# A change to a kernel

A Trainium2 kernel in raw Bass. Each change is traced through the code before it is run; then its result is given, and at the end why.

## The inputs

From the reference program:

~~~python
kernel_name = 'mk_cond_resid_d2_seqx_r8_4d8286'
_drawn_inputs = setup_inputs
def setup_inputs(seed: int=0):
    np.random.seed(seed)
    _w = jnp.asarray
    def _rec_inputs():
        import jax
        import jax.numpy as jnp
        _rk = jax.random.key(seed)
        x = -0.000125 + 0.9999 * jax.random.normal(jax.random.fold_in(_rk, 1), (64, 32, 512), jnp.float32)
        _lenS = 32 - jax.random.randint(jax.random.fold_in(_rk, 7), (64,), 0, max(1, 32 // 4) + 1, jnp.int32)
        _lenS2 = 32 - jax.random.randint(jax.random.fold_in(_rk, 8), (64,), 0, max(1, 32 // 4) + 1, jnp.int32)
        itok_B_3_7 = jax.random.randint(jax.random.fold_in(_rk, 11), (64,), 3, 8, jnp.int32)
        itok_B_0_15 = jax.random.randint(jax.random.fold_in(_rk, 12), (64,), 0, 16, jnp.int32)
        return (x, itok_B_3_7, itok_B_0_15)
    x, itok_B_3_7, itok_B_0_15 = _rec_inputs()
    def _L0_cond_setup():
        import jax, jax.numpy as jnp
        import numpy as np
        MAX_LORAS, OUT, IN = (8, 512, 512)
        B, S = (4, 256)
        key = jax.random.key(seed)
        k1, k2, k3 = jax.random.split(key, 3)
        x = jax.random.normal(k1, (B, S, IN), dtype=jnp.float32)
        weight = jax.random.normal(k2, (MAX_LORAS, OUT, IN), dtype=jnp.float32) * 0.02
        adapter_ids = jax.random.randint(k3, (B,), 0, MAX_LORAS, dtype=jnp.int32)
        return {'x': x, 'weight': weight, 'adapter_ids': adapter_ids}
    _L0_cond_all = _L0_cond_setup()
    _L0_cond_in = {k: v for k, v in _L0_cond_all.items() if k in ('weight',)}
    del _L0_cond_all
    def _L1_cond_setup():
        import jax, jax.numpy as jnp
        import numpy as np
        B, C, T = (64, 32, 512)
        S, D = (16, 32)
        key = jax.random.key(seed)
        k1, k2, k3 = jax.random.split(key, 3)
        x = jax.random.normal(k1, (B, C, T), dtype=jnp.float32)
        condition = jax.random.randint(k2, (B,), 0, S, dtype=jnp.int64)
        bound = float(np.sqrt(6.0 / C))
        weights = jax.random.uniform(k3, (S, C, D), dtype=jnp.float32, minval=-bound, maxval=bound)
        return {'x': x, 'condition': condition, 'weights': weights}
    _L1_cond_all = _L1_cond_setup()
    _L1_cond_in = {k: v for k, v in _L1_cond_all.items() if k in ('weights',)}
    del _L1_cond_all
    return {'x': x, 'itok_B_3_7': itok_B_3_7, 'itok_B_0_15': itok_B_0_15, 'L0_cond_weight': _L0_cond_in['weight'], 'L1_cond_weights': _L1_cond_in['weights']}
def setup_inputs(seed=0):
    import zlib
    import numpy as np
    out = dict(_drawn_inputs(seed))
    spreads = {}
    factors = {}
    for name, (base, spread) in spreads.items():
        noise = np.random.default_rng([zlib.crc32(name.encode()), seed]).standard_normal(out[name].shape)
        drawn = base * np.exp(spread * noise) if base else spread * noise
        out[name] = jnp.asarray(drawn.astype(out[name].dtype))
    for name, factor in factors.items():
        out[name] = (out[name] * factor).astype(out[name].dtype)
    return out
~~~

## The kernel

This version passes the check below. Lines that stand in the diff are not repeated here, as marked.

~~~python
from contextlib import ExitStack
import concourse.bass as bass
# ... lines 3 to 8 stand in the diff
ALU = mybir.AluOpType
AX = mybir.AxisListType
P = 128
BATCH, CH, STEPS = 64, 32, 512
ADAPTERS, CONDS = 8, 16
ROWS = BATCH * CH
SLOTS = P // CH
# ... lines 16 to 55 stand in the diff
        def sb(name, shape, dt=F32):
            return ctx.enter_context(nc.sbuf_tensor(name, shape, dt))
        def sem(name):
            return ctx.enter_context(nc.semaphore(name))
        w_raw = sb("w_raw", [P, RAW_BUFS, CHUNKS * STEPS])
        w_hi = sb("w_hi", [P, ADAPTERS, CHUNKS * STEPS], F32R)
        w_lo = sb("w_lo", [P, ADAPTERS, CHUNKS * STEPS], F32R)
        x_tile = sb("x_tile", [P, 2, STEPS])
        w1_rows = sb("w1_rows", [P, 2, CH])
        w1_eye = sb("w1_eye", [P, 2, CH])
        block = sb("block", [P, 2, P])
        u_hi = sb("u_hi", [P, 2, CHUNKS * P], F32R)
        u_lo = sb("u_lo", [P, 2, CHUNKS * P], F32R)
# ... lines 69 to 106 stand in the diff
        rows_zeroed = sem("rows_zeroed")
        table_step = sem("table_step")
# ... lines 109 to 115 stand in the diff
        eye_added = sem("eye_added")
        w_hi_ready = sem("w_hi_ready")
        w_split = sem("w_split")
        w1_eye_ready = sem("w1_eye_ready")
        block_ready = sem("block_ready")
        u_ready = sem("u_ready")
        u_hi_ready = sem("u_hi_ready")
        u_split = sem("u_split")
        z_ready = sem("z_ready")
        z_copied = sem("z_copied")
        z_stored = [sem(f"z_stored{i}") for i in range(2)]
        def const_of(start, width, rows=P):
            return cst[0:rows, start:start + width]
# ... lines 129 to 177 stand in the diff
                    w1_rows[:, t % 2, :], None, w1,
                    bass.IndirectOffsetOnAxis(ap=w1_index[:, t:t + 1], axis=0),
                    bounds_check=CONDS * CH - 1, oob_is_err=False).then_inc(w1_landed[t % 2], 16)
            def scatter(t):
                pool.wait_ge(z_copied, t + 1)
                nc.gpsimd.indirect_dma_start(
# ... lines 184 to 224 stand in the diff
                    z_out(t - 1, 1 - parity)
                u_high(t + 1, 1 - parity)
# ... lines 227 to 317 stand in the diff
                v.tensor_tensor(w1_eye[:, parity, :], w1_rows[:, parity, :], const_of(C_BLOCK, CH),
                                ALU.add).then_inc(w1_eye_ready, 1)
                dve.wait_ge(w1_eye_ready, t + 1)
                if not isinstance(t, int) or t >= 2:
                    dve.wait_ge(u_ready, t - 1)
                shape = [P, SLOTS, CH]
                v.tensor_tensor(block[:, parity, :].rearrange("p (j d) -> p j d", d=CH),
                                w1_eye[:, parity, :].unsqueeze(1).broadcast_to(shape),
                                const_of(C_MASK, SLOTS).unsqueeze(2).broadcast_to(shape),
                                ALU.mult).then_inc(block_ready, 1)
            def u_low(t, parity):
                dve.wait_ge(u_hi_ready, t + 1)
                if not isinstance(t, int) or t >= 2:
# ... lines 331 to 375 stand in the diff
                if not isinstance(t, int) or t >= 2:
                    pe.wait_ge(u_split, t - 1)
                for c in range(CHUNKS):
                    last = nc.tensor.matmul(u_ps[parity][:, c * P:(c + 1) * P],
# ... lines 380 to 408 stand in the diff
    x = np.ascontiguousarray(x)
    id0, id1 = np.asarray(itok_B_3_7), np.asarray(itok_B_0_15)
    ids = np.concatenate([id0[:, None], id1[:, None], np.broadcast_to(id0[None, :], (BATCH, BATCH))], axis=1)
    w0 = np.asarray(L0_cond_weight).transpose(0, 2, 1).reshape(ADAPTERS, CHUNKS, P, STEPS).transpose(0, 2, 1, 3)
    arrays = {
        "x": x.reshape(ROWS, STEPS),
        "ids": np.ascontiguousarray(ids),
        "w0": np.ascontiguousarray(w0).reshape(ADAPTERS, P, CHUNKS * STEPS),
        "w1": np.ascontiguousarray(np.asarray(L1_cond_weights).reshape(CONDS * CH, CH)),
        "const": constants(),
    }
    nc = bacc.Bacc("TRN2", target_bir_lowering=False, num_devices=1)
    args = {n: nc.dram_tensor(n, a.shape, mybir.dt.from_np(a.dtype), kind="ExternalInput").ap()
            for n, a in arrays.items()}
    out = nc.dram_tensor("out", (ROWS, STEPS), F32, kind="ExternalOutput").ap()
    build(nc, out=out, **args)
    done = run_bass_kernel_spmd(nc, [arrays], core_ids=[0])
    return done.results[0]["out"].reshape(BATCH, CH, STEPS)
~~~

## The check

Each version is built for the chip and then run in the instruction-level simulator with its race detector on. The run must end, and the outputs must be finite and agree with the reference within bounds. A version can fail by a data race, a semaphore race, a deadlock, NaN or inf, wrong values, a read of memory that it has not written, or a refusal by the build. The simulator fills memory that was never written with NaN and refuses most reads of bytes that still belong to an earlier tile.

## Change 1, to the kernel above

~~~diff
--- before.py
+++ after.py
@@ -3,6 +3,7 @@
 import numpy as np
 from concourse import mybir
 F32 = mybir.dt.float32
+BF16 = mybir.dt.bfloat16
 F32R = mybir.dt.float32r
 I32 = mybir.dt.int32
 U32 = mybir.dt.uint32
@@ -16,40 +17,30 @@
 CHUNKS = STEPS // P
 MIN_TILES = BATCH // SLOTS
 MAX_TILES = (BATCH + ADAPTERS * (SLOTS - 1)) // SLOTS
-PAIRS = MAX_TILES // 2
-MIN_PAIRS = MIN_TILES // 2
-LISTED = MAX_TILES + 2
 RAW_BUFS = 4
-C_IDENT = 0
-C_CHMASK = C_IDENT + P
-C_MASK = C_CHMASK + SLOTS
-C_XROW = C_MASK + SLOTS
+C_SLOT = 0
+C_BEFORE = C_SLOT + MAX_TILES * SLOTS
+C_XROW = C_BEFORE + BATCH
 C_WROW = C_XROW + 1
-C_BLOCK = C_WROW + 1
-C_SLOT = C_BLOCK + CH
-C_BATCH = C_SLOT + LISTED * SLOTS
-C_BEFORE = C_BATCH + P
-C_ONES = C_BEFORE + BATCH
-C_END = C_ONES + P
+C_IDENT = C_WROW + 1
+C_MASK = C_IDENT + P
+C_BLOCK = C_MASK + SLOTS
+C_END = C_BLOCK + CH
 M_USED = 0
 M_N_USED = M_USED + ADAPTERS
-M_N_PAIRS = M_N_USED + 1
-M_PLACE = M_N_PAIRS + 1
-M_END = M_PLACE + LISTED
+M_N_TILES = M_N_USED + 1
+M_PLACE = M_N_TILES + 1
+M_END = M_PLACE + MAX_TILES
 def constants():
     c = np.zeros((P, C_END), np.float32)
     row = np.arange(P)
-    c[:, C_IDENT:C_IDENT + P] = np.eye(P)
-    slot = row[:, None] // CH == np.arange(SLOTS)
-    c[:, C_CHMASK:C_CHMASK + SLOTS] = slot * CH
-    c[:, C_MASK:C_MASK + SLOTS] = slot
+    c[:, C_SLOT:C_BEFORE] = np.arange(MAX_TILES * SLOTS)
+    c[:, C_BEFORE:C_XROW] = np.arange(BATCH) < row[:, None]
     c[:, C_XROW] = ROWS + row % CH
     c[:, C_WROW] = row % CH
-    c[:, C_BLOCK:C_BLOCK + CH] = row[:, None] % CH == np.arange(CH)
-    c[:, C_SLOT:C_BATCH] = np.arange(LISTED * SLOTS)
-    c[:, C_BATCH:C_BEFORE] = row[:, None] - BATCH
-    c[:, C_BEFORE:C_ONES] = np.arange(BATCH) < row[:, None]
-    c[:, C_ONES:C_END] = 1.0
+    c[:, C_IDENT:C_MASK] = np.eye(P)
+    c[:, C_MASK:C_BLOCK] = row[:, None] // CH == np.arange(SLOTS)
+    c[:, C_BLOCK:C_END] = row[:, None] % CH == np.arange(CH)
     return c
 def build(nc, x, ids, w0, w1, const, out):
     with ExitStack() as ctx:
@@ -69,38 +60,37 @@
         z_tile = sb("z_tile", [P, 2, STEPS])
         cst = sb("cst", [P, C_END])
         idt = sb("idt", [BATCH, 2 + BATCH], I32)
-        idf = sb("idf", [BATCH, 2])
-        onehot = sb("onehot", [BATCH, ADAPTERS])
+        ones = sb("ones", [BATCH, P], BF16)
+        ones_row = sb("ones_row", [P, ADAPTERS])
+        onehot = sb("onehot", [BATCH, ADAPTERS], BF16)
+        below = sb("below", [BATCH, ADAPTERS])
         same_before = sb("same_before", [BATCH, BATCH])
         rank = sb("rank", [BATCH, 1])
-        id1_wide = sb("id1_wide", [BATCH, P])
-        tiles_i = sb("tiles_i", [P, ADAPTERS], I32)
-        tiles_s = sb("tiles_s", [P, ADAPTERS], I32)
-        tiles = sb("tiles", [P, ADAPTERS])
-        tiles_end = sb("tiles_end", [P, ADAPTERS])
-        tiles_from = sb("tiles_from", [P, ADAPTERS])
-        present = sb("present", [P, ADAPTERS])
-        places_end = sb("places_end", [P, ADAPTERS])
-        places = sb("places", [P, ADAPTERS])
-        named = sb("named", [P, ADAPTERS])
+        batch_at = sb("batch_at", [BATCH, SLOTS, P], BF16)
+        cond_at = sb("cond_at", [BATCH, SLOTS, P], BF16)
+        tiles = sb("tiles", [P, ADAPTERS], I32)
+        tiles_end = sb("tiles_end", [1, ADAPTERS])
+        present = sb("present", [1, ADAPTERS])
+        places_end = sb("places_end", [1, ADAPTERS])
+        named = sb("named", [1, ADAPTERS])
         at_place = sb("at_place", [1, ADAPTERS, ADAPTERS])
         base_terms = sb("base_terms", [BATCH, ADAPTERS])
         base = sb("base", [BATCH, 1])
-        in_slot = sb("in_slot", [BATCH, LISTED * SLOTS])
-        picked = sb("picked", [P, 2 * LISTED, SLOTS])
-        picked_sum = sb("picked_sum", [P, 2 * LISTED])
-        x_index = sb("x_index", [P, LISTED], U32)
-        w1_index = sb("w1_index", [P, LISTED], U32)
+        in_slot = sb("in_slot", [BATCH, MAX_TILES * SLOTS], BF16)
+        x_index = sb("x_index", [P, MAX_TILES], U32)
+        w1_index = sb("w1_index", [P, MAX_TILES], U32)
         last_tile = sb("last_tile", [1, 1])
-        tile_no = sb("tile_no", [1, LISTED])
-        ended = sb("ended", [1, LISTED, ADAPTERS])
-        half_i = sb("half_i", [1, 1], I32)
+        tile_no = sb("tile_no", [1, MAX_TILES])
+        ended = sb("ended", [1, MAX_TILES, ADAPTERS])
         meta = sb("meta", [1, M_END], I32)
         counts_ps = ctx.enter_context(nc.psum_tensor("counts_ps", [P, ADAPTERS], F32))
-        slots_ps = ctx.enter_context(nc.psum_tensor("slots_ps", [P, 2 * LISTED * SLOTS], F32))
+        batch_ps = ctx.enter_context(nc.psum_tensor("batch_ps", [P, MAX_TILES], F32))
+        cond_ps = ctx.enter_context(nc.psum_tensor("cond_ps", [P, MAX_TILES], F32))
         u_ps = [ctx.enter_context(nc.psum_tensor(f"u_ps{i}", [P, CHUNKS * P], F32)) for i in range(2)]
         z_ps = [ctx.enter_context(nc.psum_tensor(f"z_ps{i}", [P, STEPS], F32)) for i in range(2)]
         tables_landed = sem("tables_landed")
+        rest_landed = sem("rest_landed")
+        chunk_landed = [sem(f"chunk_landed{i}") for i in range(CHUNKS)]
         raw_landed = [sem(f"raw_landed{i}") for i in range(RAW_BUFS)]
         x_landed = [sem(f"x_landed{i}") for i in range(2)]
         w1_landed = [sem(f"w1_landed{i}") for i in range(2)]
@@ -109,7 +99,12 @@
         onehot_ready = sem("onehot_ready")
         counts_ready = sem("counts_ready")
         in_slot_ready = sem("in_slot_ready")
-        slots_ready = sem("slots_ready")
+        batch_ready = sem("batch_ready")
+        cond_ready = sem("cond_ready")
+        zeroed = sem("zeroed")
+        cond_zeroed = sem("cond_zeroed")
+        batch_at_ready = sem("batch_at_ready")
+        cond_at_ready = sem("cond_at_ready")
         used_ready = sem("used_ready")
         index_ready = sem("index_ready")
         meta_ready = sem("meta_ready")
@@ -129,49 +124,60 @@
         def entry(eng, at, largest, least=0):
             return eng.value_load(meta[0:1, at:at + 1] if isinstance(at, int) else meta[0:1, bass.ds(at, 1)],
                                   min_val=least, max_val=largest)
-        def optional_pairs(eng, n_pairs, pair, last=None):
-            def from_pair(i):
-                if i == PAIRS:
-                    if last:
-                        last(i)
-                    return
-                with eng.If(n_pairs > i):
-                    pair(i)
-                    from_pair(i + 1)
-                if last:
-                    with eng.Else():
-                        last(i)
-            from_pair(MIN_PAIRS)
-        SPLIT_PAIRS = (ADAPTERS - 2) // 2
+        SPLIT_TILES = ADAPTERS - 2
+        def split_count(k):
+            return CHUNKS + k
+        def slot_rows(at):
+            rows = at[:].rearrange("b j (i c) -> b (j i) c", c=CH)
+            return rows[:, 0:SLOTS * SLOTS:SLOTS + 1, :]
+        def loop_start(t):
+            assert t % 2 == 0
+            return t // 2
         prog = ctx.enter_context(nc.Block())
         @prog.sync
         def _(sp):
+            sp.dma_start(cst[:, 0:C_IDENT], const[:, 0:C_IDENT]).then_inc(tables_landed, 16)
             sp.dma_start(idt[:], ids).then_inc(tables_landed, 16)
-            sp.dma_start(cst[:], const).then_inc(tables_landed, 16)
+            sp.dma_start(cst[:, C_IDENT:C_END], const[:, C_IDENT:C_END]).then_inc(rest_landed, 16)
             sp.wait_ge(used_ready, 1)
+            which = entry(sp, M_USED, ADAPTERS - 1)
+            for c in range(CHUNKS):
+                sp.dma_start(w_raw[:, 0, c * STEPS:(c + 1) * STEPS],
+                             w0[bass.ds(which, 1), :, c * STEPS:(c + 1) * STEPS].rearrange("a p n -> p (a n)")
+                             ).then_inc(chunk_landed[c], 16)
+            sp.wait_ge(meta_ready, 1)
             n_used = entry(sp, M_N_USED, ADAPTERS, 1)
             def load_from(k):
                 with sp.If(n_used > k):
                     if k >= RAW_BUFS:
-                        sp.wait_ge(w_split, k - RAW_BUFS + 1)
+                        sp.wait_ge(w_split, split_count(k - RAW_BUFS))
+                    for parity in range(2):
+                        sp.wait_ge(x_landed[parity], 16 * ((k - parity) // 2 + 1))
                     which = entry(sp, M_USED + k, ADAPTERS - 1)
                     sp.dma_start(w_raw[:, k % RAW_BUFS, :],
                                  w0[bass.ds(which, 1)].rearrange("a p n -> p (a n)")
                                  ).then_inc(raw_landed[k % RAW_BUFS], 16)
                     if k + 1 < ADAPTERS:
                         load_from(k + 1)
-            load_from(0)
+            load_from(1)
         @prog.gpsimd
         def _(pool):
+            nc.gpsimd.memset(batch_at[:], 0.0).then_inc(zeroed, 1)
+            nc.gpsimd.memset(ones[:], 1.0)
+            pool.wait_ge(zeroed, 1)
+            nc.gpsimd.iota(slot_rows(batch_at), pattern=[[0, SLOTS], [0, CH]], base=-BATCH,
+                           channel_multiplier=1,
+                           allow_small_or_imprecise_dtypes=True).then_inc(batch_at_ready, 1)
             nc.gpsimd.memset(x_tile[:], 0.0).then_inc(rows_zeroed, 1)
             pool.wait_ge(rows_zeroed, 1)
-            def gather(t):
+            def gather_x(t):
                 if t >= 2:
                     pool.wait_ge(u_ready, t - 1)
                 nc.gpsimd.indirect_dma_start(
                     x_tile[:, t % 2, :], None, x,
                     bass.IndirectOffsetOnAxis(ap=x_index[:, t:t + 1], axis=0),
                     bounds_check=ROWS - 1, oob_is_err=False).then_inc(x_landed[t % 2], 16)
+            def gather_w1(t):
                 if t >= 2:
                     pool.wait_ge(w1_eye_ready, t - 1)
                 nc.gpsimd.indirect_dma_start(
@@ -184,41 +190,56 @@
                     out, bass.IndirectOffsetOnAxis(ap=x_index[:, t:t + 1], axis=0),
                     z_tile[:, t % 2, :], None,
                     bounds_check=ROWS - 1, oob_is_err=False).then_inc(z_stored[t % 2], 16)
-            def pair(i):
-                for t in (2 * i, 2 * i + 1):
-                    gather(t + 2)
-                    if t >= 1:
-                        scatter(t - 1)
+            def finish(tiles):
+                scatter(tiles - 2)
+                scatter(tiles - 1)
+                for parity in range(2):
+                    pool.wait_ge(z_stored[parity], 16 * ((tiles + 1 - parity) // 2))
+            def ahead(t):
+                gather_x(t + 2)
+                gather_w1(t + 2)
+                if t >= 1:
+                    scatter(t - 1)
+            def from_tile(t):
+                if t + 2 == MAX_TILES:
+                    scatter(t - 1)
+                    finish(MAX_TILES)
+                    return
+                with pool.If(n_tiles > t + 2):
+                    ahead(t)
+                    from_tile(t + 1)
+                with pool.Else():
+                    scatter(t - 1)
+                    finish(t + 2)
             pool.wait_ge(index_ready, 1)
-            gather(0)
-            gather(1)
-            for i in range(MIN_PAIRS):
-                pair(i)
+            gather_x(0)
+            pool.wait_ge(index_ready, 2)
+            gather_w1(0)
+            gather_x(1)
+            gather_w1(1)
+            for t in range(MIN_TILES - 2):
+                ahead(t)
             pool.wait_ge(meta_ready, 1)
-            n_pairs = entry(pool, M_N_PAIRS, PAIRS, MIN_PAIRS)
-            def last(i):
-                scatter(2 * i - 1)
-                for parity in range(2):
-                    pool.wait_ge(z_stored[parity], 16 * i)
-                    pool.wait_ge(x_landed[parity], 16 * (i + 1))
-                    pool.wait_ge(w1_landed[parity], 16 * (i + 1))
-            optional_pairs(pool, n_pairs, pair, last)
+            n_tiles = entry(pool, M_N_TILES, MAX_TILES, MIN_TILES)
+            from_tile(MIN_TILES - 2)
         @prog.scalar
         def _(act):
+            act.wait_ge(cond_zeroed, 1)
+            act.wait_ge(tables_landed, 32)
+            nc.scalar.copy(slot_rows(cond_at),
+                           idt[:, 1:2].unsqueeze(2).broadcast_to([BATCH, SLOTS, CH])).then_inc(cond_at_ready, 1)
             def weight_hi(k):
-                act.wait_ge(eye_added, k + 1)
+                act.wait_ge(eye_added, split_count(k))
                 nc.scalar.copy(w_hi[:, k, :], w_raw[:, k % RAW_BUFS, :]).then_inc(w_hi_ready, 1)
             def u_high(t, parity):
                 act.wait_ge(u_ready, t + 1)
                 nc.scalar.copy(u_hi[:, parity, :], u_ps[parity][:]).then_inc(u_hi_ready, 1)
             def z_out(t, parity):
                 act.wait_ge(z_ready, t + 1)
-                uses = (t - parity) // 2 if isinstance(t, int) else (t - parity) * 8
-                if isinstance(t, int):
-                    if t >= 2:
-                        act.wait_ge(z_stored[parity], 16 * uses)
-                else:
-                    act.wait_ge(z_stored[parity], uses)
+                if not isinstance(t, int):
+                    act.wait_ge(z_stored[parity], (t - parity) * 8)
+                elif t >= 2:
+                    act.wait_ge(z_stored[parity], 16 * (t // 2))
                 nc.scalar.copy(z_tile[:, parity, :], z_ps[parity][:]).then_inc(z_copied, 1)
             def half(t, parity, k=None):
                 if not isinstance(t, int) or t >= 1:
@@ -227,91 +248,120 @@
                 if k is not None:
                     with act.If(n_used > k):
                         weight_hi(k)
-            def pair(i, k=None):
-                half(2 * i, 0, k)
-                half(2 * i + 1, 1, None if k is None else k + 1)
-            weight_hi(0)
+            def from_tile(t):
+                if t + 1 == MAX_TILES:
+                    z_out(t - 1, (t - 1) % 2)
+                    z_out(t, t % 2)
+                    return
+                with act.If(n_tiles > t + 1):
+                    half(t, t % 2)
+                    from_tile(t + 1)
+                with act.Else():
+                    z_out(t - 1, (t - 1) % 2)
+                    z_out(t, t % 2)
+            for c in range(CHUNKS):
+                act.wait_ge(eye_added, c + 1)
+                at = slice(c * STEPS, (c + 1) * STEPS)
+                nc.scalar.copy(w_hi[:, 0, at], w_raw[:, 0, at]).then_inc(w_hi_ready, 1)
+            u_high(0, 0)
             act.wait_ge(meta_ready, 1)
             n_used = entry(act, M_N_USED, ADAPTERS, 1)
-            n_pairs = entry(act, M_N_PAIRS, PAIRS, MIN_PAIRS)
-            u_high(0, 0)
+            n_tiles = entry(act, M_N_TILES, MAX_TILES, MIN_TILES)
             with act.If(n_used > 1):
                 weight_hi(1)
-            for i in range(SPLIT_PAIRS):
-                pair(i, 2 * i + 2)
-            with act.Fori(SPLIT_PAIRS, MIN_PAIRS) as i:
-                pair(i)
-            optional_pairs(act, n_pairs, pair, lambda pairs: z_out(2 * pairs - 1, 1))
+            for t in range(SPLIT_TILES):
+                half(t, t % 2, t + 2)
+            with act.Fori(loop_start(SPLIT_TILES), loop_start(MIN_TILES - 2)) as i:
+                half(2 * i, 0)
+                half(2 * i + 1, 1)
+            half(MIN_TILES - 2, 0)
+            from_tile(MIN_TILES - 1)
         @prog.vector
         def _(dve):
-            steps = [0]
-            def link(ins):
-                steps[0] += 1
+            marked = [0]
+            def mark(ins):
+                marked[0] += 1
                 ins.then_inc(table_step, 1)
-                dve.wait_ge(table_step, steps[0])
+                return marked[0]
+            def after(step):
+                dve.wait_ge(table_step, step)
             v = nc.vector
+            v.memset(cond_at[:], 0.0).then_inc(cond_zeroed, 1)
+            ones_set = mark(v.memset(ones_row[:], 1.0))
             dve.wait_ge(tables_landed, 32)
-            link(v.tensor_copy(idf[:], idt[:, 0:2]))
-            v.tensor_scalar(onehot[:], const_of(C_SLOT, ADAPTERS, BATCH), idf[:, 0:1], None,
-                            ALU.is_equal).then_inc(onehot_ready, 1)
-            link(v.scalar_tensor_tensor(same_before[:], idt[:, 2:2 + BATCH], idf[:, 0:1],
-                                        const_of(C_BEFORE, BATCH, BATCH), ALU.is_equal, ALU.mult,
-                                        accum_out=rank[:]))
-            link(v.tensor_scalar(id1_wide[:], const_of(C_ONES, P, BATCH), idf[:, 1:2], None, ALU.mult))
+            adapter_no = const_of(C_SLOT, ADAPTERS, BATCH)
+            v.tensor_scalar(onehot[:], adapter_no, idt[:, 0:1], None, ALU.is_equal).then_inc(onehot_ready, 1)
+            mark(v.tensor_scalar(below[:], adapter_no, idt[:, 0:1], None, ALU.is_lt))
+            ranked = mark(v.scalar_tensor_tensor(same_before[:], idt[:, 2:2 + BATCH], idt[:, 0:1],
+                                                 const_of(C_BEFORE, BATCH, BATCH), ALU.is_equal, ALU.mult,
+                                                 accum_out=rank[:]))
             dve.wait_ge(counts_ready, 1)
-            link(v.tensor_scalar(tiles_i[:], counts_ps[:], float(SLOTS - 1), None, ALU.add))
-            link(v.tensor_scalar(tiles_s[:], tiles_i[:], SLOTS.bit_length() - 1, None, ALU.logical_shift_right))
-            link(v.tensor_copy(tiles[:], tiles_s[:]))
-            link(v.tensor_scalar(present[:], tiles[:], 1.0, None, ALU.min))
-            link(v.tensor_tensor_scan(places_end[:], const_of(C_ONES, ADAPTERS), present[:], 0.0,
-                                      ALU.mult, ALU.add))
-            link(v.tensor_tensor(places[:], places_end[:], present[:], ALU.subtract))
-            link(v.tensor_tensor(named[:], present[:], const_of(C_SLOT, ADAPTERS), ALU.mult))
+            tiled = mark(v.tensor_scalar(tiles[:], counts_ps[:], 1.0 / SLOTS, 0.5 - 0.5 / SLOTS,
+                                         ALU.mult, ALU.add))
+            seen = mark(v.tensor_scalar(present[:], counts_ps[0:1, :], 0.0, None, ALU.is_gt))
+            after(tiled)
+            based = mark(v.scalar_tensor_tensor(base_terms[:], tiles[0:BATCH, :], float(SLOTS), below[:],
+                                                ALU.mult, ALU.mult, accum_out=base[:]))
+            after(seen)
+            placed = mark(v.tensor_tensor_scan(places_end[:], ones_row[0:1, :], present[:], 0.0,
+                                               ALU.mult, ALU.add))
+            after(based)
+            v.tensor_scalar(in_slot[:], const_of(C_SLOT, MAX_TILES * SLOTS, BATCH), rank[:], base[:],
+                            ALU.subtract, ALU.is_equal).then_inc(in_slot_ready, 1)
+            naming = mark(v.tensor_tensor(named[:], present[:], const_of(C_SLOT, ADAPTERS, 1), ALU.mult))
             sq = [1, ADAPTERS, ADAPTERS]
-            link(v.tensor_tensor(at_place[:],
-                                 const_of(C_SLOT, ADAPTERS, 1).unsqueeze(2).broadcast_to(sq),
-                                 places[0:1, :].unsqueeze(1).broadcast_to(sq), ALU.is_equal))
-            link(v.tensor_tensor(at_place[:], at_place[:],
-                                 named[0:1, :].unsqueeze(1).broadcast_to(sq), ALU.mult))
+            after(placed)
+            matched = mark(v.tensor_tensor(at_place[:],
+                                           const_of(C_SLOT + 1, ADAPTERS, 1).unsqueeze(2).broadcast_to(sq),
+                                           places_end[:].unsqueeze(1).broadcast_to(sq), ALU.is_equal))
+            tiled_to = mark(v.tensor_tensor_scan(tiles_end[:], ones_row[0:1, :], tiles[0:1, :], 0.0,
+                                                 ALU.mult, ALU.add))
+            after(matched)
+            matched = mark(v.tensor_tensor(at_place[:], at_place[:],
+                                           named[:].unsqueeze(1).broadcast_to(sq), ALU.mult))
+            dve.wait_ge(batch_ready, 1)
+            v.tensor_scalar(x_index[:], batch_ps[:], float(CH), const_of(C_XROW, 1), ALU.mult,
+                            ALU.add).then_inc(index_ready, 1)
+            after(matched)
             with nc.allow_low_precision(reason="small whole numbers"):
-                link(v.tensor_reduce(meta[:, M_USED:M_USED + ADAPTERS], at_place[:], AX.X, ALU.add))
-            v.tensor_copy(meta[:, M_N_USED:M_N_USED + 1],
-                          places_end[0:1, ADAPTERS - 1:ADAPTERS]).then_inc(used_ready, 1)
-            link(v.tensor_tensor_scan(tiles_end[:], const_of(C_ONES, ADAPTERS), tiles[:], 0.0,
-                                      ALU.mult, ALU.add))
-            link(v.tensor_tensor(tiles_from[:], tiles_end[:], tiles[:], ALU.subtract))
-            link(v.scalar_tensor_tensor(base_terms[:], tiles_from[0:BATCH, :], float(SLOTS), onehot[:],
-                                        ALU.mult, ALU.mult, accum_out=base[:]))
-            v.tensor_scalar(in_slot[:], const_of(C_SLOT, LISTED * SLOTS, BATCH), rank[:], base[:],
-                            ALU.subtract, ALU.is_equal).then_inc(in_slot_ready, 1)
-            dve.wait_ge(slots_ready, 1)
-            full = [P, 2 * LISTED, SLOTS]
-            link(v.tensor_tensor(picked[:], slots_ps[:].rearrange("p (t j) -> p t j", j=SLOTS),
-                                 const_of(C_CHMASK, SLOTS).unsqueeze(1).broadcast_to(full), ALU.mult))
-            link(v.tensor_reduce(picked_sum[:], picked[:], AX.X, ALU.add))
-            link(v.tensor_scalar(x_index[:], picked_sum[:, 0:LISTED], const_of(C_XROW, 1), None, ALU.add))
-            v.tensor_scalar(w1_index[:], picked_sum[:, LISTED:2 * LISTED], const_of(C_WROW, 1), None,
+                v.tensor_reduce(meta[:, M_USED:M_USED + ADAPTERS], at_place[:], AX.X,
+                                ALU.add).then_inc(used_ready, 1)
+            dve.wait_ge(cond_ready, 1)
+            v.tensor_scalar(w1_index[:], cond_ps[:], float(CH), const_of(C_WROW, 1), ALU.mult,
                             ALU.add).then_inc(index_ready, 1)
-            link(v.tensor_scalar(last_tile[:], tiles_end[0:1, ADAPTERS - 1:ADAPTERS], -1.0, None, ALU.add))
-            link(v.tensor_scalar(tile_no[:], const_of(C_SLOT, LISTED, 1), last_tile[:], None, ALU.min))
-            wide = [1, LISTED, ADAPTERS]
-            link(v.tensor_tensor(ended[:], tiles_end[0:1, :].unsqueeze(1).broadcast_to(wide),
-                                 tile_no[:].unsqueeze(2).broadcast_to(wide), ALU.is_le))
-            link(v.tensor_tensor(ended[:], ended[:], present[0:1, :].unsqueeze(1).broadcast_to(wide),
-                                 ALU.mult))
+            after(tiled_to)
+            lasting = mark(v.tensor_scalar(last_tile[:], tiles_end[:, ADAPTERS - 1:ADAPTERS], -1.0, None,
+                                           ALU.add))
+            mark(v.tensor_copy(meta[:, M_N_TILES:M_N_TILES + 1], tiles_end[:, ADAPTERS - 1:ADAPTERS]))
+            mark(v.tensor_copy(meta[:, M_N_USED:M_N_USED + 1], places_end[:, ADAPTERS - 1:ADAPTERS]))
+            after(lasting)
+            after(mark(v.tensor_scalar(tile_no[:], const_of(C_SLOT, MAX_TILES, 1), last_tile[:], None, ALU.min)))
+            wide = [1, MAX_TILES, ADAPTERS]
+            after(mark(v.tensor_tensor(ended[:], tiles_end[:].unsqueeze(1).broadcast_to(wide),
+                                       tile_no[:].unsqueeze(2).broadcast_to(wide), ALU.is_le)))
+            after(mark(v.tensor_tensor(ended[:], ended[:], present[:].unsqueeze(1).broadcast_to(wide),
+                                       ALU.mult)))
             with nc.allow_low_precision(reason="small whole numbers"):
-                link(v.tensor_reduce(meta[:, M_PLACE:M_PLACE + LISTED], ended[:], AX.X, ALU.add))
-            link(v.tensor_scalar(half_i[:], tiles_end[0:1, ADAPTERS - 1:ADAPTERS], 1.0, None, ALU.add))
-            v.tensor_scalar(meta[:, M_N_PAIRS:M_N_PAIRS + 1], half_i[:], 1, None,
-                            ALU.logical_shift_right).then_inc(meta_ready, 1)
-            def add_eye(k):
-                dve.wait_ge(raw_landed[k % RAW_BUFS], 16 * (k // RAW_BUFS + 1))
-                diag = w_raw[:, k % RAW_BUFS, :].rearrange("p (m c) -> p m c", c=P)[:, 0:CHUNKS * CHUNKS:CHUNKS + 1, :]
-                v.tensor_tensor(diag, diag, const_of(C_IDENT, P).unsqueeze(1).broadcast_to([P, CHUNKS, P]),
+                v.tensor_reduce(meta[:, M_PLACE:M_PLACE + MAX_TILES], ended[:], AX.X,
+                                ALU.add).then_inc(meta_ready, 1)
+            def diag_blocks(k, chunks):
+                blocks = w_raw[:, k % RAW_BUFS, :].rearrange("p (m c) -> p m c", c=P)
+                return blocks[:, chunks.start * (CHUNKS + 1):(chunks.stop - 1) * (CHUNKS + 1) + 1:CHUNKS + 1, :]
+            def add_eye(k, chunks=range(CHUNKS)):
+                diag = diag_blocks(k, chunks)
+                v.tensor_tensor(diag, diag, const_of(C_IDENT, P).unsqueeze(1).broadcast_to([P, len(chunks), P]),
                                 ALU.add).then_inc(eye_added, 1)
+            def weight_eye(k):
+                dve.wait_ge(raw_landed[k % RAW_BUFS], 16 * (k // RAW_BUFS if k % RAW_BUFS == 0 else k // RAW_BUFS + 1))
+                add_eye(k)
             def weight_lo(k):
-                dve.wait_ge(w_hi_ready, k + 1)
+                dve.wait_ge(w_hi_ready, split_count(k))
                 v.tensor_tensor(w_lo[:, k, :], w_raw[:, k % RAW_BUFS, :], w_hi[:, k, :].bitcast(F32),
+                                ALU.subtract).then_inc(w_split, 1)
+            def chunk_lo(c):
+                dve.wait_ge(w_hi_ready, c + 1)
+                at = slice(c * STEPS, (c + 1) * STEPS)
+                v.tensor_tensor(w_lo[:, 0, at], w_raw[:, 0, at], w_hi[:, 0, at].bitcast(F32),
                                 ALU.subtract).then_inc(w_split, 1)
             def diagonal(t, parity):
                 dve.wait_ge(w1_landed[parity], 16 * (t // 2 + 1) if isinstance(t, int) else (t - parity) * 8 + 16)
@@ -331,45 +381,62 @@
                     dve.wait_ge(z_ready, t - 1)
                 v.tensor_tensor(u_lo[:, parity, :], u_ps[parity][:], u_hi[:, parity, :].bitcast(F32),
                                 ALU.subtract).then_inc(u_split, 1)
-            def half(t, parity, k=None):
-                if k is None:
-                    diagonal(t + 2, parity)
-                    u_low(t + 1, 1 - parity)
+            def half(t, parity):
+                u_low(t + 1, 1 - parity)
+                diagonal(t + 2, parity)
+            def from_tile(t):
+                if t + 2 == MAX_TILES:
+                    u_low(t + 1, (t + 1) % 2)
                     return
-                with dve.If(n_used > k):
-                    add_eye(k)
-                diagonal(t + 2, parity)
-                u_low(t + 1, 1 - parity)
-                with dve.If(n_used > k):
-                    weight_lo(k)
-            def pair(i, k=None):
-                half(2 * i, 0, k)
-                half(2 * i + 1, 1, None if k is None else k + 1)
+                with dve.If(n_tiles > t + 2):
+                    half(t, t % 2)
+                    from_tile(t + 1)
+                with dve.Else():
+                    u_low(t + 1, (t + 1) % 2)
+            dve.wait_ge(rest_landed, 16)
+            for c in range(CHUNKS):
+                dve.wait_ge(chunk_landed[c], 16)
+                add_eye(0, range(c, c + 1))
+                if c == CHUNKS - 2:
+                    diagonal(0, 0)
+                if c >= 1:
+                    chunk_lo(c - 1)
+            chunk_lo(CHUNKS - 1)
+            u_low(0, 0)
+            diagonal(1, 1)
             dve.wait_ge(meta_ready, 1)
             n_used = entry(dve, M_N_USED, ADAPTERS, 1)
-            n_pairs = entry(dve, M_N_PAIRS, PAIRS, MIN_PAIRS)
-            diagonal(0, 0)
-            add_eye(0)
-            diagonal(1, 1)
-            weight_lo(0)
-            u_low(0, 0)
+            n_tiles = entry(dve, M_N_TILES, MAX_TILES, MIN_TILES)
             with dve.If(n_used > 1):
-                add_eye(1)
-                weight_lo(1)
-            for i in range(SPLIT_PAIRS):
-                pair(i, 2 * i + 2)
-            with dve.Fori(SPLIT_PAIRS, MIN_PAIRS) as i:
-                pair(i)
-            optional_pairs(dve, n_pairs, pair)
+                weight_eye(1)
+            for t in range(SPLIT_TILES + 1):
+                half(t, t % 2)
+                with dve.If(n_used > t + 1):
+                    weight_lo(t + 1)
+                    if t + 2 < ADAPTERS:
+                        with dve.If(n_used > t + 2):
+                            weight_eye(t + 2)
+            half(SPLIT_TILES + 1, (SPLIT_TILES + 1) % 2)
+            with dve.Fori(loop_start(SPLIT_TILES + 2), loop_start(MIN_TILES - 2)) as i:
+                half(2 * i, 0)
+                half(2 * i + 1, 1)
+            from_tile(MIN_TILES - 2)
         @prog.tensor
         def _(pe):
-            pe.wait_ge(tables_landed, 32)
+            pe.wait_ge(batch_at_ready, 1)
             pe.wait_ge(onehot_ready, 1)
-            nc.tensor.matmul(counts_ps[:], const_of(C_ONES, P, BATCH), onehot[:]).then_inc(counts_ready, 1)
+            nc.tensor.matmul(counts_ps[:], ones[:], onehot[:]).then_inc(counts_ready, 1)
             pe.wait_ge(in_slot_ready, 1)
-            n = LISTED * SLOTS
-            nc.tensor.matmul(slots_ps[:, 0:n], const_of(C_BATCH, P, BATCH), in_slot[:])
-            nc.tensor.matmul(slots_ps[:, n:2 * n], id1_wide[:], in_slot[:]).then_inc(slots_ready, 1)
+            slot_of = in_slot[:].rearrange("b (t j) -> b j t", j=SLOTS)
+            for j in range(SLOTS):
+                last = nc.tensor.matmul(batch_ps[:], batch_at[:, j, :], slot_of[:, j, :],
+                                        start=(j == 0), stop=(j == SLOTS - 1))
+            last.then_inc(batch_ready, 1)
+            pe.wait_ge(cond_at_ready, 1)
+            for j in range(SLOTS):
+                last = nc.tensor.matmul(cond_ps[:], cond_at[:, j, :], slot_of[:, j, :],
+                                        start=(j == 0), stop=(j == SLOTS - 1))
+            last.then_inc(cond_ready, 1)
             def stage1(t, parity):
                 pe.wait_ge(x_landed[parity], 16 * (t // 2 + 1) if isinstance(t, int) else (t - parity) * 8 + 16)
                 pe.wait_ge(block_ready, t + 1)
@@ -380,29 +447,47 @@
                                             x_tile[:, parity, c * P:(c + 1) * P], block[:, parity, :])
                 last.then_inc(u_ready, 1)
             def stage2(t, parity):
-                place = entry(pe, M_PLACE + t, ADAPTERS - 1)
+                if isinstance(t, int) and t == 0:
+                    place = None
+                else:
+                    place = entry(pe, M_PLACE + t, ADAPTERS - 1)
                 pe.wait_ge(u_split, t + 1)
-                pe.wait_ge(w_split, place + 1)
+                if place is not None:
+                    pe.wait_ge(w_split, place + split_count(0))
                 if not isinstance(t, int) or t >= 2:
                     pe.wait_ge(z_copied, t - 1)
-                passes = [(u, w, c) for c in range(CHUNKS) for u, w in ((u_hi, w_hi), (u_hi, w_lo), (u_lo, w_hi))]
-                for n, (u, w, c) in enumerate(passes):
-                    last = nc.tensor.matmul(z_ps[parity][:], u[:, parity, c * P:(c + 1) * P],
-                                            w[:, bass.ds(place, 1), c * STEPS:(c + 1) * STEPS],
-                                            start=(n == 0), stop=(n == len(passes) - 1))
+                for c in range(CHUNKS):
+                    if place is None:
+                        pe.wait_ge(w_split, c + 1)
+                    for n, (u, w) in enumerate(((u_hi, w_hi), (u_hi, w_lo), (u_lo, w_hi))):
+                        at = slice(c * STEPS, (c + 1) * STEPS)
+                        last = nc.tensor.matmul(z_ps[parity][:], u[:, parity, c * P:(c + 1) * P],
+                                                w[:, 0, at] if place is None else w[:, bass.ds(place, 1), at],
+                                                start=(c == 0 and n == 0), stop=(c == CHUNKS - 1 and n == 2))
                 last.then_inc(z_ready, 1)
-            def pair(i):
-                stage1(2 * i + 1, 1)
-                stage2(2 * i, 0)
-                stage1(2 * i + 2, 0)
-                stage2(2 * i + 1, 1)
+            def half(t, parity):
+                stage1(t + 1, 1 - parity)
+                stage2(t, parity)
+            def from_tile(t):
+                if t + 1 == MAX_TILES:
+                    stage2(t, t % 2)
+                    return
+                with pe.If(n_tiles > t + 1):
+                    half(t, t % 2)
+                    from_tile(t + 1)
+                with pe.Else():
+                    stage2(t, t % 2)
+            stage1(0, 0)
+            stage1(1, 1)
+            stage2(0, 0)
             pe.wait_ge(meta_ready, 1)
-            n_pairs = entry(pe, M_N_PAIRS, PAIRS, MIN_PAIRS)
-            stage1(0, 0)
-            pair(0)
-            with pe.Fori(1, MIN_PAIRS) as i:
-                pair(i)
-            optional_pairs(pe, n_pairs, pair)
+            n_tiles = entry(pe, M_N_TILES, MAX_TILES, MIN_TILES)
+            half(1, 1)
+            with pe.Fori(1, loop_start(MIN_TILES - 2)) as i:
+                half(2 * i, 0)
+                half(2 * i + 1, 1)
+            half(MIN_TILES - 2, 0)
+            from_tile(MIN_TILES - 1)
 def kernel(x, itok_B_3_7, itok_B_0_15, L0_cond_weight, L1_cond_weights):
     import concourse.bacc as bacc
     from concourse.bass_utils import run_bass_kernel_spmd
~~~

### Trace

1. The diff, in order:
- Constants: drops pairs; 22-wide tables; cst reordered as SLOT 0, BEFORE 88, XROW 152, WROW 153, IDENT 154, then MASK and BLOCK. M_PLACE has 22 entries.
- Buffers: bf16 `ones`, `onehot`, `batch_at`, `cond_at`, `in_slot`; int32 `tiles`; `slots_ps` becomes `batch_ps` and `cond_ps`.
- Semaphores: `rest_landed`, `chunk_landed[4]`, `batch_ready`, `cond_ready` and the zeroing ones are new.
- SP: table loads split, weight 0 in four chunks, later weights held on `x_landed`.
- Pool: iota, x and w1 gathers separated, per-tile tail.
- ACT: conditions, chunked high part, per-tile tail.
- DVE: `link` becomes `mark`/`after`; new arithmetic; chunked weight 0; `u_low` before `diagonal`.
- PE: accumulated index matmuls, static place for tile 0, per-tile tail.

2. Tables. The first cst DMA and idt give `tables_landed` 32, covering columns 0..153: SLOT, BEFORE, XROW, WROW. IDENT, MASK and BLOCK are first read by `add_eye` and `diagonal`, both after `dve.wait_ge(rest_landed, 16)`. No column is read early.

3. Are the DVE steps ordered? The Trainium skill warns that DVE read-after-write needs a semaphore. Marks: ones 1, below 2, ranked 3, tiled 4, seen 5, based 6, placed 7, naming 8, matched 9, tiled_to 10, matched 11. The base term reads `tiles` and `below` after 4. The places scan reads `present` after 5. `in_slot` reads rank and base after 6. `at_place` reads `places_end` after 7; its product reads `named` after 9; the reduce follows 11. `last_tile` follows 10, and the rest of the chain is waited step by step. Each closes.

4. Arithmetic. `tiles` = count*0.25 + 0.375 into int32. Counts 0,1,2,3,4,5 give 0.375, 0.625, 0.875, 1.125, 1.375, 1.625; rounding to nearest gives 0,1,1,1,1,2, the ceiling of count/4. Truncation would give 0 for count 1. The Trainium skill does not say how the conversion rounds; the offset fits nearest, and this stays a residual risk. Base sums 4*tiles over lower adapters through `is_lt`, which is the start slot.

5. Legality. `idt[:, 0:1]` is an int32 pointer scalar beside fp32 data. The Trainium skill, on DVE scalar operands, says a pointer scalar is read at its own dtype and converted; ids are small. `rank` and `base` are both fp32, satisfying the shared-dtype rule. GpSimd touches no PSUM.

6. Index matmuls. `slot_rows` takes rows 0,5,10,15 of 16, so slot j is filled only on channel block j. Values b-64 are exact in bf16, as are conditions 0..15. Summed over j, partition p gets its own slot's b-64. Index = (b-64)*32 + 2048 + p%32 = 32b + p%32. An empty slot gives at least 2048 and is skipped by the bounds check. An empty w1 slot gives p%32, a valid row. x_tile is zeroed beforehand, so skipped rows are finite.

7. Who writes the matmul operands? `batch_at` is memset, waited through `zeroed`, filled by iota. `ones` is memset before iota with no increment of its own; PE waits `batch_at_ready` from iota. The Trainium skill calls GPSIMD per-Q7 strict FIFO and completes an instruction when all eight cores are done, so each core's `ones` share precedes its iota share. `cond_at`: DVE memset, ACT waits `cond_zeroed`, PE waits `cond_at_ready`.

8. PSUM. Could DVE's read of `batch_ps` meet PE's write of `cond_ps` in one bank? They do overlap in time. The placement by `psum_tensor` is not printed. With one bank per tensor, seven of eight banks are used and they are apart. `counts_ps` reads finish before `in_slot_ready`. The batch group ends before the cond group starts, so the start flag breaks no open sum.

9. Weight counts. `eye_added`, `w_hi_ready` and `w_split` each get 4 for weight 0, then 1 per weight. Weight k uses `split_count(k)` = 4+k before the eye increments for the high copy (k=1 needs 5, k=7 needs 11: right). PE waits place+4: place 1 needs 5, right. SP at k=4 waits `w_split` 4, meaning slot 0 is free; at k=5 waits 5. `raw_landed[0]` first counts at k=4, and `weight_eye(4)` waits 16: right. Chunk c's diagonal block is 5c, columns 640c, inside chunk c.

10. Is there a startup cycle? DVE: eyes 0 and 1, `chunk_lo(0)`, eye 2, `diagonal(0)`, `chunk_lo(1)`, eye 3, the other low parts, `u_low(0)`, `diagonal(1)`. PE stage1(0) needs block 1; ACT `u_high(0)` follows the chunk copies; `u_low(0)` follows. stage1(1) needs block 2, and stage2(0) needs `w_split` 1..4. SP k=1 needs `x_landed` 16 on both, supplied by gathers without waits. `weight_eye(1)` gives 5, ACT copies, and `half(0)` proceeds. It closes.

11. Middle trip, t=3. DVE does `u_low(4)`, `diagonal(5)`, `weight_lo(4)`, `weight_eye(5)`. Weight 5 needs tile 5 landed (`x_landed[1]` 48, `x_landed[0]` 48) and `w_split` 5. `gather_x(5)` waits `u_ready` 4; `u_low(4)` already implied `u_ready` 5. Before that gather, Pool does scatter(1), needing z_copied 2 from ACT `half(2)`, whose predecessor work needs only eye 7, done in DVE trip 1. PE stage2(4) can need place 4, whose low part is in trip 3. No cycle. Reusing x_landed across SP and PE is sound: gather t+2 follows PE's wait for gather t.

12. Overwrite hazards. `u_high(t+1)` follows `z_out(t-1)` (z_ready t), so u_hi is free. `u_lo` waits z_ready t-1. stage1 waits `u_split` t-1. Reversing `u_low` and `diagonal` needs block t+1 from the previous trip, which exists.

13. Tails, n_tiles 16: DVE loop 8..13, then Else `u_low(15)`. PE loop 2..13, half(14), stage2(15). ACT loop 6..13, half(14) gives z 13 and u 15, then z 14, 15. Pool scatters 0..12 in the static loop, then 13, 14, 15, and waits 128 on each parity. With 22: PE ends at stage2(21), ACT at z_out(20), z_out(21), Pool at scatters 19, 20, 21, DVE at `u_low(21)`. All 22 index columns suffice, since gathers are gated by n_tiles > t+2.

14. Places: `place+1 == places_end` times `named` drops absent adapters. Tile 0 always has place 0, so the static index is right. Space shrinks in tables and grows by about 2 KiB in `batch_at` and `cond_at`.

15. Weighing. No certain fault is found. The riskiest new access is the reuse of `w_raw` slots with changed counts, closed by `sp.wait_ge(w_split, split_count(k - RAW_BUFS))`. Residual risks are int32 rounding and bank placement of the small PSUM tensors. The forecast is a pass.

Verdict before the run: it passes the check (chance of passing: 82 in 100).

### Result

The version passed the check.

## Why change 1 passed

A near version failed with a data race:

~~~text
RaceCondition: Single-core race (core 0)
READ(meta) without proper synchronization with prior op WRITE(meta) which is DVE instruction #20, but this READ is only synchronized with DVE instructions through #16.
Prior Instruction I-892 : DVE TensorCopy out=[dt.int32@meta_set+8:[[32, 1], [1, 1]]] in=[dt.float32@places_end_set+7:[[8, 1], [1, 1]]]  update:S[table_step]++1
Current Instruction I-86 :  SP TensorLoad out=[R[SP_tmp_load_meta_85]] in=[dt.int32@meta_set+8:[[32, 1], [1, 1]]] 
~~~

From that version to this one:

~~~diff
--- before.py
+++ after.py
@@ -146,4 +146,5 @@
                              w0[bass.ds(which, 1), :, c * STEPS:(c + 1) * STEPS].rearrange("a p n -> p (a n)")
                              ).then_inc(chunk_landed[c], 16)
+            sp.wait_ge(meta_ready, 1)
             n_used = entry(sp, M_N_USED, ADAPTERS, 1)
             def load_from(k):
~~~

The easiest place to break was SP's read of the adapter count. The old code raised `used_ready` on the `M_N_USED` copy. Now the `tensor_reduce` into `M_USED` raises it, and `mark(v.tensor_copy(meta[:, M_N_USED:M_N_USED + 1], ...))` comes later. So `used_ready` covers `which = entry(sp, M_USED, ADAPTERS - 1)` but not `n_used = entry(sp, M_N_USED, ADAPTERS, 1)`.

The near version lacks `sp.wait_ge(meta_ready, 1)` between them. Its message names the pair: the SP TensorLoad of `meta_set+8`, ordered with DVE only through #16, against DVE TensorCopy #20 writing that word. M_N_USED is 8, so this is the same entry.

The added wait is sufficient by the code. The `lasting`, M_N_TILES, M_N_USED and `tile_no` instructions are marks 12, 13, 14 and 15. `after(mark(...))` on `tile_no` waits for 15, which includes the copy, before the reduce that raises `meta_ready`. The deciding rule, that a cross-engine read must be synchronized with the completion of the write, as the wait on `meta_ready` does here, fits the message and the overview page of the Trainium skill. The chunk loads of weight 0 stay ahead of the new wait. The wait closes no cycle, since the DVE table work up to `meta_ready` needs nothing from SP's weight loads.

The trace in hindsight. The forecast was right, but no step examined SP's read of `M_N_USED`, the access that broke the near version. Step 3 supplies part of the reason by following the DVE marks; step 9 counts SP's weight semaphores and skips `meta_ready`.

Step 10 is false in "supplied by gathers without waits": Pool first meets `pool.wait_ge(index_ready, 1)`, and `gather_x(1)` also stands behind `pool.wait_ge(index_ready, 2)`. SP's k=1 load is behind `meta_ready` too. No cycle results.

The doubts on int32 rounding in step 4 and bank placement in step 8 rested on unprinted behaviour. The pass shows neither fails in the simulator for the run made; the chip was not run.

To carry over. When a semaphore's increment moves to an earlier instruction, list every word its waiters read and check that each write still precedes the increment or is covered by a later wait, as `meta_ready` covers `M_N_USED` here.
